# A change to a kernel

A Trainium2 kernel in raw Bass. Each change is traced through the code before it is run; then its result is given, and at the end why.

## The inputs

The reference program's inputs, by name, type and shape:

~~~text
x: float32 [2, 256, 48, 48]
L0_conv_ln_g: float32 [256]
L0_conv_ln_b: float32 [256]
L0_conv_skip_scale: float32 [1]
L0_conv_proj_W: float32 [256, 256]
L0_conv_proj_b: float32 [256]
L0_conv_in_W: float32 [64, 128]
L0_conv_conv_W: float32 [128, 1, 3, 3]
L0_conv_conv_b: float32 [128]
L0_conv_x_proj_W: float32 [4, 36, 128]
L0_conv_dt_W: float32 [4, 128, 4]
L0_conv_dt_b: float32 [4, 128]
L0_conv_A_logs: float32 [512, 16]
L0_conv_Ds: float32 [512]
L0_conv_onorm_g: float32 [128]
L0_conv_onorm_b: float32 [128]
L0_conv_out_W: float32 [128, 64]
L1_ffn_gate_w: float32 [256, 8]
L1_ffn_gate_b: float32 [8]
L1_ffn_W1: float32 [8, 256, 512]
L1_ffn_b1: float32 [8, 512]
L1_ffn_W2: float32 [8, 512, 256]
L1_ffn_b2: float32 [8, 256]
~~~

## The kernel

This version passes the check below. Parts that the changes do not touch are left out, as marked.

~~~python
import math
from contextlib import ExitStack
import concourse.bass as bass
from concourse import mybir
F32 = mybir.dt.float32
BF16 = mybir.dt.bfloat16
F32R = mybir.dt.float32r
U32 = mybir.dt.uint32
I32 = mybir.dt.int32
ALU = mybir.AluOpType
ACT = mybir.ActivationFunctionType
AX = mybir.AxisListType
B, C, H, W = 2, 256, 48, 48
L = H * W
NT = B * L
BR = 4
U = B * BR
DM = C // BR
D = 128
K = 4
R, N = 4, 16
WC = 768
NCH = L // WC
# ... lines 24 to 29 stand in the diff
NB = WC // 128
FLIP, HEAT = 10, 2
TT = 384
NTT = NT // TT
TPI = L // TT
KB = NT // 128
E, HF = 8, 512
HB = HF // 128
TILES = 2 * NT // 128 + E - 1
FAR = 8192
BROWS = 40
ROUND = 12582912.0
class Space:
    def __init__(self, nc, ctx, tag):
        self.nc, self.ctx, self.tag = nc, ctx, tag
    def sb(self, name, shape, dt=F32):
        return self.ctx.enter_context(self.nc.sbuf_tensor(f"{self.tag}_{name}", shape, dt))
    def ps(self, name, shape, dt=F32):
        return self.ctx.enter_context(self.nc.psum_tensor(f"{self.tag}_{name}", shape, dt))
    def sem(self, name):
        return self.nc.alloc_semaphore(f"{self.tag}_{name}")
def products(pe, out, highs, lows, start, stop):
    (wh, xh), (wl, xl) = highs, lows
    pe.matmul(out, wl, xh, start=start, stop=False)
    pe.matmul(out, wh, xl, start=False, stop=False)
    return pe.matmul(out, wh, xh, start=False, stop=stop)
# ... lines 56 to 64 stand in the diff
        a_log = s.sb("a_log", [D, K, N])
        a_exp = s.sb("a_exp", [D, K, N])
# ... lines 67 to 83 stand in the diff
        loads.append((keep["out_W"][:, :], w["out_W"]))
        loads.append((keep["ln_g"][:, :], w["ln_g"].rearrange("(h p) -> p h", h=2)))
        loads.append((keep["ln_b"][:, :], w["ln_b"].rearrange("(h p) -> p h", h=2)))
        loads.append((keep["proj_b"][:, :], w["proj_b"].rearrange("(h p) -> p h", h=2)))
        loads.append((keep["proj_W"][:, :, :], w["proj_W"].rearrange("(h p) n -> p h n", h=2)))
        loads.append((keep["skip"][:, :], w["skip_scale"].partition_broadcast(64)))
        loads.append((a_log[:, :, :], w["A_logs"].rearrange("(k d) n -> d k n", k=K)))
        n_loads = len(loads)
        block = ctx.enter_context(nc.Block())
        @block.sync
# ... lines 94 to 101 stand in the diff
            pool.memset(keep["ones"][:, :], 1.0).then_inc(pool_set, 1)
            pool.memset(keep["eps"][:, :], 1e-5).then_inc(pool_set, 1)
            pool.memset(keep["ln_2_20"][:, :], 20 * math.log(2.0))
            pool.memset(sel_f32[:, :, :], 0.0).then_inc(ones_set, 1)
            pool.wait_ge(ones_set, 2)
            pool.affine_select(out=keep["ident"][:, :], in_=keep["ident"][:, :], compare_op=ALU.not_equal,
                               fill=1.0, base=0, pattern=[[-1, 128]], channel_multiplier=1).then_inc(ident_set, 1)
            for part in range(2):
                pool.wait_ge(ident_set, part + 1)
                v = sel_f32[:, :, :]
                pool.affine_select(out=v, in_=v, compare_op=ALU.not_equal, fill=1.0, base=-N * part,
                                   pattern=[[-1, N], [0, 128]], channel_multiplier=1).then_inc(ident_set, 1)
            pool.wait_ge(ident_set, 3)
            pool.tensor_copy(keep["b_sel"][:, :, :], sel_f32[:, :, :])
# ... lines 116 to 150 stand in the diff
        s = Space(nc, ctx, tag)
        x = s.sb("x", [128, LN, 2, TT])
        xc = s.sb("xc", [128, LN, 2, TT])
        sq = s.sb("sq", [128, LN, 2, TT])
        sd = s.sb("sd", [128, LN, TT])
        rs = s.sb("rs", [128, LN, TT])
        ps_m = s.ps("ps_m", [128, LN, 512])
# ... lines 158 to 166 left out
        def _(sp):
            for ln in range(LN):
                sp.sem_inc(link[ln], 1)
                sp.sem_inc(gone[ln], 16)
            with sp.Fori(0, B) as b:
                with sp.Fori(0, TPI // LN) as i:
                    for ln in range(LN):
                        sp.wait_ge(link[ln], b * (STEP * TPI // LN) + i * STEP + 1)
                        sp.dma_start(x[:, ln, :, :], sv[b, i * LN + ln]).then_inc(came[ln], 16)
                    for ln in range(LN):
                        sp.wait_ge(link[ln], b * (STEP * TPI // LN) + i * STEP + STEP + 1)
# ... lines 178 to 194 left out
        def _(dve):
            with dve.Fori(0, NTT // LN) as i:
                for ln in range(LN):
                    dve.wait_ge(link[ln], i * STEP + 2)
                    mean = ps_m[:, ln, 0:TT].unsqueeze(1).to_broadcast([128, 2, TT])
                    dve.tensor_tensor(xc[:, ln, :, :], x[:, ln, :, :], mean, ALU.subtract).then_inc(link[ln], 1)
                for ln in range(LN):
                    dve.wait_ge(link[ln], i * STEP + 7)
                    inv = rs[:, ln, :].unsqueeze(1).to_broadcast([128, 2, TT])
                    dve.tensor_tensor(xc[:, ln, :, :], xc[:, ln, :, :], inv, ALU.mult).then_inc(link[ln], 1)
        @block.scalar
        def _(act):
            with act.Fori(0, NTT // LN) as i:
# ... lines 208 to 211 left out
                for ln in range(LN):
                    act.wait_ge(link[ln], i * STEP + 5)
                    act.activation(sd[:, ln, :], ps_v[:, ln, 0:TT], ACT.Ln, bias=keep["eps"][:, 0:1]).then_inc(link[ln], 1)
                for ln in range(LN):
                    act.wait_ge(link[ln], i * STEP + 6)
                    act.activation(rs[:, ln, :], sd[:, ln, :], ACT.Exp, scale=-0.5).then_inc(link[ln], 1)
                for ln in range(LN):
                    act.wait_ge(link[ln], i * STEP + 8)
                    for h in range(2):
                        last = act.activation(sq[:, ln, h, :], xc[:, ln, h, :], ACT.Identity,
                                              scale=keep["ln_g"][:, h:h + 1], bias=keep["ln_b"][:, h:h + 1])
                    last.then_inc(link[ln], 1)
def turned(x, at, size):
    return x.rearrange("p (w h) -> p h w", h=H)[:, at // W:(at + size) // W, :]
def like(x, view):
    return x if len(view.shape) == 2 else x.rearrange("p (a b) -> p a b", b=W)
# ... lines 228 to 455 stand in the diff
        ring = lambda name, n, shape=(128, WC), dt=F32: [s.sb(f"{name}{i}", list(shape), dt) for i in range(n)]
        CR, SR, PR, HR, DR, WR = 6, 2, 3, 6, 4, 2
        dd = ring("dd", 2, (128, 2, WC))
        cut = ring("cut", 2, dt=F32R)
        c_rep, b_rep = ring("c_rep", CR), ring("b_rep", SR)
        da, bu = ring("da", DR), ring("bu", SR)
        rows = ring("rows", 2, (N, WC))
        du_t = ring("du_t", 2, (128, WC + NB * N))
        warm = ring("warm", WR, (128, NB, 128))
        h, hc, y = ring("h", N), ring("hc", HR), ring("y", 2)
        ps_p = [s.ps(f"ps_p{i}", [128, 1024]) for i in range(PR)]
        ps_y = s.ps("ps_y", [128, 1024])
# ... lines 468 to 471 left out
        cut_clear, spread_done, ex_done, mult_done, bu_done, scan_done, hc_done, sum_done, y_taken = (
            s.sem(x) for x in ("cut_clear", "spread_done", "ex_done", "mult_done", "bu_done", "scan_done", "hc_done", "sum_done", "y_taken"))
# ... lines 474 to 490 left out
        def _(sp):
            def load_step(u, st, tile0):
# ... lines 493 to 495 left out
                sp.dma_start(dd[st % 2][:, :, :], P["dd"][u, k, cn]).then_inc(dd_here[st % 2], 16)
                sp.dma_start(cut[st % 2][0:2 * N, :].bitcast(F32), P["cut"][u, k, :, :, cn * WC:cn * WC + WC].rearrange("a n l -> (a n) l")).then_inc(dd_here[st % 2], 16)
# ... lines 498 to 508 left out
            def unit(u, first, last):
                for t in range(TILES):
                    st, n = divmod(t, N)
                    k, cn, _, _ = steps[st]
                    at = u * TILES + t
# ... lines 514 to 556 left out
        def _(pe):
# ... lines 558 to 582 left out
            def turn(u, t, first, last):
                slot_free(u, place(t), first, last)
                w = warm_at(t)
                pe.wait_ge(warm_done, u * NW + w + 1)
                for b in range(NB):
                    mm = pe.transpose(ps_p[place(t) % PR][:, b * 128:b * 128 + 128], warm[w % WR][:, b, :], keep["ident"][:, :])
                mm.then_inc(turned_done, 1)
# ... lines 590 to 623 left out
        def _(act):
# ... lines 625 to 634 left out
            def heat(u, t, first):
# ... lines 636 to 640 left out
                for b in range(NB):
                    at = WC + b * N + n
                    last = act.activation(warm[w % WR][:, b, :], du_t[st % 2][:, b * 128:b * 128 + 128], ACT.Identity,
                                          scale=du_t[st % 2][:, at:at + 1])
                last.then_inc(warm_done, 1)
            def unit(u, first, last):
                for t in range(TILES):
# ... lines 648 to 667 left out
                    if n in SOFT:
                        dst = ps_p[place(t) % PR][:, 0:WC]
# ... lines 670 to 676 left out
                    else:
                        dst = da[cool_at(t) % DR][:, :]
# ... lines 679 to 693 left out
        def _(dve):
# ... lines 695 to 701 left out
            def scan(u, t, first):
# ... lines 703 to 718 left out
                at = 0 if back else WC - 1
# ... lines 720 to 737 left out
        def _(pool):
            def drive(u, t, first):
                st, n = divmod(t, N)
                f = soft_at(t)
                pool.wait_ge(dd_here[st % 2], u * (48 * STEP // 2) + 48 * (st // 2) + 48)
                pool.wait_ge(b_here[f % SR], u * (16 * NS // SR) + 16 * (f // SR) + 16)
                if not (first and f < SR):
                    tile = next(x for x in range(-TILES, TILES) if x % N in SOFT and soft_at(x) == f - SR)
                    pool.wait_ge(scan_done, u * TILES + tile + 1 + 3)
                pool.tensor_tensor(bu[f % SR][:, :], dd[st % 2][:, 1, :], b_rep[f % SR][:, :], ALU.mult).then_inc(bu_done, 1)
# ... lines 748 to 770 left out
def merge_phase(nc, P, keep):
    LN = 6
    LAST = 13
    with ExitStack() as ctx:
# ... lines 775 to 777 left out
        xs = s.sb("xs", [128, 2, L])
# ... lines 779 to 817 left out
        def _(dve):
            with dve.Fori(0, U // 2) as i:
                for k in range(2):
                    dve.wait_ge(came[k], i * (16 * (K + 2)) + 16 * (K + 2))
                    for g in range(TL):
                        base = i * (2 * PU) + (k * PU + g * LAST + PU + 1)
                        for ln in range(LN):
                            at = (g * LN + ln) * TT
                            dve.wait_ge(link[ln], base)
                            dve.tensor_tensor(a[ln][:, :], y4[:, k, 0, at:at + TT], y4[:, k, 2, at:at + TT], ALU.add).then_inc(link[ln], 1)
                        for ln in range(LN):
                            at = (g * LN + ln) * TT
                            dve.wait_ge(link[ln], base + 1)
                            dve.scalar_tensor_tensor(yy[ln][:, :], xs[:, k, at:at + TT], keep["d_sum"][:, 0:1],
                                                     a[ln][:, :], ALU.mult, ALU.add).then_inc(link[ln], 1)
# ... lines 833 to 843 left out
                        for ln in range(LN):
                            at = (g * LN + ln) * TT
# ... lines 846 to 864 left out
        def _(act):
            with act.Fori(0, U // 2) as i:
                for k in range(2):
                    for g in range(TL):
# ... lines 869 to 878 left out
                        for ln in range(LN):
                            act.wait_ge(link[ln], base + 10)
                            act.activation(ya[ln][:, :], yy[ln][:, :], ACT.Identity, scale=keep["onorm_g"][:, 0:1],
                                           bias=keep["onorm_b"][:, 0:1]).then_inc(link[ln], 1)
# ... lines 883 to 902 left out
        at = lambda x, i, ln: x[:, :, bass.ds(i * (LN * TT) + ln * TT, TT)]
# ... lines 904 to 1003 left out
        hi_done, lo_done = s.sem("hi_done"), s.sem("lo_done")
# ... lines 1005 to 1072 left out
        ps_b = s.ps("ps_b", [128, LN, 512])
# ... lines 1074 to 1080 left out
        at = lambda x, i, ln: x[:, :, bass.ds(i * (LN * TT) + ln * TT, TT)]
# ... lines 1082 to 1180 left out
def gate_phase(nc, P, w, keep, xl, we):
    with ExitStack() as ctx:
        s = Space(nc, ctx, "gate")
        raw = [s.sb(f"raw{i}", [128, 2 * HF]) for i in range(2)]
        rows = s.sb("rows", [BROWS, HF + C])
        gw = s.sb("gw", [128, 2, E])
        gb = s.sb("gb", [128, E])
        xt = [s.sb(f"xt{i}", [128, 2, C]) for i in range(2)]
        small = lambda name, n=E, dt=F32: s.sb(name, [128, KB, n], dt)
        lg, top, dif = (small(n) for n in ("lg", "top", "dif"))
# ... lines 1191 to 1193 left out
        one = s.sb("one", [128, 2, KB, E])
# ... lines 1195 to 1199 left out
        ident = s.sb("ident", [128, 2, KB])
# ... lines 1201 to 1211 left out
        ps_c = s.ps("ps_c", [128, 2, 512])
        ps_r = s.ps("ps_r", [128, 2, 512])
        ps_i = s.ps("ps_i", [128, 512])
        loaded, gate_full, step_done, ex_done = s.sem("loaded"), s.sem("gate_full"), s.sem("step_done"), s.sem("ex_done")
# ... lines 1216 to 1231 left out
        def _(sp):
# ... lines 1233 to 1239 left out
            def weights(n):
                src, parts, _, _ = srcs[n]
# ... lines 1242 to 1253 left out
        def _(pool):
# ... lines 1255 to 1264 left out
            for n in range(2 * E):
                _, _, hi, lo = srcs[n]
# ... lines 1267 to 1296 left out
        def _(act):
            def cut(n):
                _, parts, hi, _ = srcs[n]
                act.wait_ge(raw_here[n % 2], 16 * (n // 2 + 1))
                act.activation(hi, raw[n % 2][:, :], ACT.Copy).then_inc(hi_cut, 1)
# ... lines 1302 to 1316 left out
        def _(dve):
            dve.wait_ge(rows_cut, 1)
            dve.tensor_tensor(we["rows"][32:32 + E, :], rows[32:32 + E, :], we["rows"][32:32 + E, :].bitcast(F32), ALU.subtract)
# ... lines 1320 to 1344 left out
            for c in range(2):
                at = iota[:, 0:KB]
# ... lines 1347 to 1377 left out
            for c in range(2):
                v = tot[:, :, c, :].rearrange("p e j -> p j e")
                last = dve.tensor_tensor(v, v, ps_r[:, c, 0:KB * E].rearrange("p (j e) -> p j e", e=E), ALU.add)
            last.then_inc(rank_done, 1)
            dve.wait_ge(rank_done, 9)
            for c in range(2):
                v = tot[:, :, c, :].rearrange("p e j -> p j e")
                last = dve.tensor_tensor(one[:, c, :, :], one[:, c, :, :], v, ALU.mult)
# ... lines 1386 to 1422 left out
            dve.tensor_copy(we["to"][:, :], ids[:, :])
def expert_phase(nc, P, keep, acc, we, out):
    with ExitStack() as ctx:
        s = Space(nc, ctx, "moe")
        ring = lambda name, n, shape, dt=F32: [s.sb(f"{name}{i}", shape, dt) for i in range(n)]
# ... lines 1428 to 1444 left out
        ov = out.rearrange("b (h p) y x -> b p h (y x)", h=2)
# ... lines 1446 to 1471 left out
        def _(sp):
# ... lines 1473 to 1476 left out
            def load(t):
                if t >= 2:
                    sp.wait_ge(both_done, BL * (t - 1))
                for c in range(2):
                    at = 1 + FAR * c + t * TT
# ... lines 1482 to 1579 left out
        def _(dve):
# ... lines 1581 to 1590 left out
            for i in range(TILES):
# ... lines 1592 to 1597 left out
                dve.tensor_tensor(v(h_lo[i % 2]), ps_t[i % 2][:, :], v(h_hi[i % 2]).bitcast(F32), ALU.subtract).then_inc(hl_done, 1)
            move_y(TILES - 1)
            def join(t):
                for a in range(BL):
                    dve.wait_ge(first_done, BL * t + a + 1)
                    v = yb[t % 2][:, 0, a, :]
                    dve.scalar_tensor_tensor(v, yb[t % 2][:, 1, a, :], we["v"][:, t * BL + a, 1:2], v, ALU.mult, ALU.add).then_inc(both_done, 1)
            def add(t):
                dve.wait_ge(acc_here, 16 * NTT)
                dve.wait_ge(back_done, t + 1)
                for h in range(2):
                    v = acc[:, h, t * TT:t * TT + TT]
                    last = dve.tensor_tensor(v, v, (ps_x if h == 0 else ps_h)[t % 2][:, 0:TT], ALU.add)
# ... lines 1611 to 1616 left out
def conv_attn_hybrid_kernel(nc, x, w0, w1, out):
    dram = lambda name, shape, dt=F32: nc.dram_tensor(name, shape, dt).ap()
    P = {
# ... lines 1620 to 1625 left out
        "z": dram("z_dram", (B, C, L)),
        "zn": dram("zn_dram", (B, C, L)),
        "x1": dram("x1_dram", (NTT, 128, 2, TT)),
        "x2": dram("x2_dram", (NTT, 128, 2, TT)),
        "xt": dram("xt_dram", (1 + NT, C)),
        "y2": dram("y2_dram", (2 * FAR + 1 + TILES * 128, C)),
    }
    with ExitStack() as ctx:
        s = Space(nc, ctx, "keep")
        shapes = {
            "ident": [128, 128], "ones_c": [128, 128], "ones": [128, 128], "eps": [128, 1], "ln_2_20": [128, 1],
            "ln_g": [128, 2], "ln_b": [128, 2], "proj_b": [128, 2], "proj_W": [128, 2, C],
# ... lines 1638 to 1645 stand in the diff
        with nc.cleanup_on_exit(), ExitStack() as mamba:
# ... lines 1647 to 1652 stand in the diff
            scan_phase(nc, P, keep)
            merge_phase(nc, P, keep)
        norm_phase(nc, "norm1", P["z"], P["zn"], keep)
        o_t = s.sb("o_t", [128, 2, NT])
        with ExitStack() as attn:
            f_hi, f_lo = (attn.enter_context(nc.sbuf_tensor(n, [128, 2, NT], F32R)) for n in ("f_hi", "f_lo"))
# ... lines 1659 to 1664 left out
        we["rows"], we["sel"] = s.sb("rows", [BROWS, HF + C], F32R), s.sb("sel", [BROWS, TILES])
# ... lines 1666 to 1686 left out
~~~

## The check

Each version is built for the chip and then run in the instruction-level simulator with its race detector on. The run must end, and the outputs must be finite and agree with the reference within bounds. A version can fail by a data race, a semaphore race, a deadlock, NaN or inf, wrong values, a read of memory that it has not written, or a refusal by the build. The simulator fills memory that was never written with NaN and refuses most reads of bytes that still belong to an earlier tile.

## Change 1, to the kernel above

~~~diff
--- before.py
+++ after.py
@@ -24,6 +24,8 @@
 HW_ = WC // 2
 STEPS = K * NCH
 PAIRS = 2
+STACK = 104
+PIECE = 512
 SOFT = (4, 12)
 WARM = (1, 3, 6, 8, 10, 13, 15)
 HARD = tuple(n for n in range(N) if n not in SOFT + WARM)
@@ -56,9 +58,8 @@
 def setup_phase(nc, P, w, keep):
     with ExitStack() as ctx:
         s = Space(nc, ctx, "setup")
-        dts_rows = s.sb("dts_rows", [R, K, D])
-        dtw_t = s.sb("dtw_t", [R, K, D])
-        bc_rows = s.sb("bc_rows", [2 * N, K, D])
+        dt_raw = s.sb("dt_raw", [STACK, K, D])
+        x_rows = s.sb("x_rows", [R + 2 * N, K, D])
         conv_taps = s.sb("conv_taps", [128, D, 9])
         in_w2 = s.sb("in_w2", [128, D])
         ds4 = s.sb("ds4", [D, K])
@@ -67,17 +68,19 @@
         sel_f32 = s.sb("sel_f32", [128, N, 128])
         ps_w = s.ps("ps_w", [128, 4, 512])
         loaded, ones_set, ident_set = s.sem("loaded"), s.sem("ones_set"), s.sem("ident_set")
-        weff_ps, bc_ps, exp_done, a_done = s.sem("weff_ps"), s.sem("bc_ps"), s.sem("exp_done"), s.sem("a_done")
-        pool_set, dve_done = s.sem("pool_set"), s.sem("dve_done")
+        bc_ps, exp_done, a_done = s.sem("bc_ps"), s.sem("exp_done"), s.sem("a_done")
+        pool_set, dt_clear, dt_here, dt_cut = s.sem("pool_set"), s.sem("dt_clear"), s.sem("dt_here"), s.sem("dt_cut")
         loads = []
-        loads.append((dts_rows[:, :, :], w["x_proj_W"][:, 0:R, :].rearrange("k c d -> c k d")))
-        loads.append((dtw_t[:, :, :], w["dt_W"].rearrange("k d r -> r k d")))
-        loads.append((bc_rows[:, :, :], w["x_proj_W"][:, R:, :].rearrange("k c d -> c k d")))
+        loads.append((x_rows[:, :, :], w["x_proj_W"].rearrange("k c d -> c k d")))
+        late = [(dt_raw[40:41, :, :], w["dt_b"].rearrange("(a k) d -> a k d", a=1))]
+        for r in range(2):
+            for at in (32, 96):
+                for k in (2 * r, 2 * r + 1):
+                    late.append((dt_raw[at + R * r:at + R * r + R, k, :], w["dt_W"][k].rearrange("d r -> r d")))
         for half in range(2):
             loads.append((in_w2[64 * half:64 * half + 64, :], w["in_W"]))
         loads.append((conv_taps[:, :, :], w["conv_W"].rearrange("d a y x -> (a d) (y x)").partition_broadcast(128)))
         loads.append((ds4[:, :], w["Ds"].rearrange("(k d) -> d k", k=K)))
-        loads.append((keep["dt_b"][:, :], w["dt_b"].rearrange("k d -> d k")))
         loads.append((keep["conv_b"][:, :], w["conv_b"].rearrange("(d a) -> d a", a=1)))
         loads.append((keep["onorm_g"][:, :], w["onorm_g"].rearrange("(d a) -> d a", a=1)))
         loads.append((keep["onorm_b"][:, :], w["onorm_b"].rearrange("(d a) -> d a", a=1)))
@@ -94,8 +97,13 @@
         def _(sp):
             for dst, src in loads:
                 sp.dma_start(dst, src, allow_slow_non_contiguous=True).then_inc(loaded, 16)
+            sp.wait_ge(dt_clear, 1)
+            for dst, src in late:
+                sp.dma_start(dst, src, allow_slow_non_contiguous=True).then_inc(dt_here, 16)
         @block.gpsimd
         def _(pool):
+            pool.memset(dt_raw[:, :, :], 0.0).then_inc(dt_clear, 1)
+            pool.memset(keep["w_bc"][:, :, :], 0.0).then_inc(pool_set, 1)
             pool.memset(keep["ident"][:, :], 0.0).then_inc(ones_set, 1)
             pool.memset(keep["ones_c"][:, :], 1.0 / C).then_inc(pool_set, 1)
             pool.memset(keep["ones_d"][:, :], 1.0 / D).then_inc(pool_set, 1)
@@ -116,35 +124,36 @@
         @block.tensor
         def _(pe):
             pe.wait_ge(loaded, 16 * n_loads)
+            pe.wait_ge(ident_set, 1)
             for k in range(K):
-                mm = pe.matmul(ps_w[:, k, 0:D], dts_rows[:, k, :], dtw_t[:, k, :], start=True, stop=True)
-            mm.then_inc(weff_ps, 1)
-            pe.wait_ge(ident_set, 1)
-            pe.wait_ge(dve_done, 1)
-            for k in range(K):
-                mm = pe.transpose(ps_w[:, k, 256:256 + 2 * N], bc_rows[:, k, :], keep["ident"][0:2 * N, 0:2 * N])
+                mm = pe.transpose(ps_w[:, k, 0:R + 2 * N], x_rows[:, k, :], keep["ident"][0:R + 2 * N, 0:R + 2 * N])
             mm.then_inc(bc_ps, 1)
         @block.scalar
         def _(act):
             act.wait_ge(loaded, 16 * n_loads)
             act.activation(a_exp[:, :, :], a_log[:, :, :], ACT.Exp).then_inc(exp_done, 1)
+            act.wait_ge(dt_here, 16 * len(late))
+            act.activation(keep["w_dt"][:, :, :], dt_raw[:, :, :], ACT.Copy).then_inc(dt_cut, 1)
         @block.vector
         def _(dve):
-            dve.wait_ge(weff_ps, 1)
-            dve.tensor_copy(keep["w_eff"][:, :, :], ps_w[:, :, 0:D]).then_inc(dve_done, 1)
             dve.wait_ge(exp_done, 1)
             dve.wait_ge(pool_set, 4)
+            dve.wait_ge(pool_set, 5)
             dve.tensor_scalar(keep["a_neg"][:, :, :], a_exp[:, :, :], -1.0, None, ALU.mult).then_inc(a_done, 1)
-            for dy in range(3):
+            for dx in range(3):
                 for half in range(2):
                     p = slice(64 * half, 64 * half + 64)
-                    dve.tensor_tensor(keep["w_pair"][p, dy, :], in_w2[p, :], conv_taps[p, :, 3 * dy + half], ALU.mult)
-                dve.tensor_tensor(keep["w_one"][:, dy, :], in_w2[0:64, :], conv_taps[0:64, :, 3 * dy + 2], ALU.mult)
+                    dve.tensor_tensor(keep["w_pair"][p, dx, :], in_w2[p, :], conv_taps[p, :, 3 * half + dx], ALU.mult)
+                dve.tensor_tensor(keep["w_one"][:, dx, :], in_w2[0:64, :], conv_taps[0:64, :, 6 + dx], ALU.mult)
             dve.tensor_reduce(keep["d_sum"][:, :], ds4[:, :], AX.X, ALU.add)
             dve.wait_ge(bc_ps, 1)
-            for r in range(2):
-                dve.tensor_copy(keep["w_bc"][:, :, :].rearrange("d p (b r n) -> d r p b n", b=2, r=2)[:, r],
-                                ps_w[:, 2 * r:2 * r + 2, 256:256 + 2 * N].rearrange("d p (b n) -> d p b n", b=2))
+            for p in range(PAIRS):
+                for k in range(2):
+                    d = p + 2 * k
+                    for to, at, n in ((N * k, R, N), (2 * N + R * k, 0, R), (4 * N + N * k, R + N, N)):
+                        dve.tensor_copy(keep["w_bc"][:, p, to:to + n], ps_w[:, d, at:at + n])
+            dve.wait_ge(dt_cut, 1)
+            dve.tensor_tensor(keep["w_dt_lo"][:, :, :], dt_raw[0:64, :, :], keep["w_dt"][0:64, :, :].bitcast(F32), ALU.subtract)
 def norm_phase(nc, tag, src, dst, keep):
     LN = 6
     with ExitStack() as ctx:
@@ -228,228 +237,275 @@
 def delta_phase(nc, P, keep):
     with ExitStack() as ctx:
         s = Space(nc, ctx, "delta")
-        pad = s.sb("pad", [128, 2, H + 2, W + 2])
-        xs = [s.sb(f"xs{i}", [128, L]) for i in range(2)]
+        img = [s.sb(f"img{i}", [128, L + 2 * W]) for i in range(2)]
+        xs = [s.sb(f"xs{i}", [128, L]) for i in range(3)]
         xt = [s.sb(f"xt{i}", [128, L]) for i in range(2)]
-        ring = lambda name: [s.sb(f"{name}{i}", [128, WC]) for i in range(3)]
-        mag, pos, lg, dm = ring("mag"), ring("pos"), ring("lg"), ring("dm")
-        dd = [s.sb(f"dd{i}", [128, 2, WC]) for i in range(3)]
-        bc = [s.sb(f"bc{i}", [4 * N, L]) for i in range(2)]
-        b_hi = [s.sb(f"b_hi{i}", [2 * N, L], F32R) for i in range(2)]
-        b_lo = [s.sb(f"b_lo{i}", [2 * N, L], F32R) for i in range(2)]
-        ps_a = [s.ps(f"ps_a{i}", [128, 2, 512]) for i in range(3)]
-        ps_b = s.ps("ps_b", [4 * N, 512])
-        ps_c = s.ps("ps_c", [128, 512])
-        cleared, x_done, xt_done = s.sem("cleared"), s.sem("x_done"), s.sem("xt_done")
-        img_here = [s.sem("img_here0"), s.sem("img_here1")]
-        xs_out = [s.sem("xs_out0"), s.sem("xs_out1")]
-        a_full, b_full, b_taken, c_full, c_taken = (s.sem(x) for x in ("a_full", "b_full", "b_taken", "c_full", "c_taken"))
-        mag_done, ex_done, lg_done, hi_done = (s.sem(x) for x in ("mag_done", "ex_done", "lg_done", "hi_done"))
-        dm_done, co_done, sm_done, delta_done = (s.sem(x) for x in ("dm_done", "co_done", "sm_done", "delta_done"))
-        du_done, lo_done = s.sem("du_done"), s.sem("lo_done")
-        dd_out = [s.sem(f"dd_out{i}") for i in range(3)]
+        bc = [s.sb(f"bc{i}", [6 * N, L]) for i in range(2)]
+        cut = [s.sb(f"cut{i}", [STACK, L], F32R) for i in range(2)]
+        mag = [s.sb(f"mag{i}", [128, PIECE]) for i in range(3)]
+        de = [s.sb(f"de{i}", [128, 2 * L]) for i in range(2)]
+        du = [s.sb(f"du{i}", [128, 2 * L]) for i in range(2)]
+        ps_a = [s.ps(f"ps_a{i}", [128, PIECE]) for i in range(3)]
+        ps_e = [s.ps(f"ps_e{i}", [128, PIECE]) for i in range(3)]
+        ps_b = s.ps("ps_b", [128, PIECE])
+        ps_c = s.ps("ps_c", [128, PIECE])
+        cleared, ones_set, xs_ready, xt_ready = s.sem("cleared"), s.sem("ones_set"), s.sem("xs_ready"), s.sem("xt_ready")
+        img_here = [s.sem(f"img_here{i}") for i in range(2)]
+        xs_out = [s.sem(f"xs_out{i}") for i in range(3)]
         bc_out = [s.sem(f"bc_out{i}") for i in range(2)]
+        dd_out = [s.sem(f"dd_out{i}") for i in range(2)]
+        a_full, b_full, c_full, c_taken = (s.sem(x) for x in ("a_full", "b_full", "c_full", "c_taken"))
+        even_taken, odd_taken, hi_done, lo_done = (s.sem(x) for x in ("even_taken", "odd_taken", "hi_done", "lo_done"))
+        mag_done, ex_done, dm_done, co_done, v_done = (s.sem(x) for x in ("mag_done", "ex_done", "dm_done", "co_done", "v_done"))
+        ln_done, de_done, du_done = (s.sem(x) for x in ("ln_done", "de_done", "du_done"))
         block = ctx.enter_context(nc.Block())
-        UP = U // 2
-        Q = STEPS
+        G = U * PAIRS
+        IG = 2 * L // PIECE
+        CG = 2 * NCH
+        LOGS = 3
+        SLOTS = (0, 1, 3, 4, 6, 7)
         src = P["xn"].rearrange("b (r c) l -> (b r) c l", r=BR)
-        halves = lambda x: x[:, :].rearrange("p (a b) -> p a b", a=2)
-        order = [(p + 2 * r, c) for p in range(PAIRS) for r in range(2) for c in range(NCH)]
         bcd = P["bc"].rearrange("u (r p) b n l -> u p b r n l", p=PAIRS)
         cutd = P["cut"].rearrange("u (r p) a n l -> u p a r n l", p=PAIRS)
+        def spans(i):
+            lo, hi = i * PIECE, i * PIECE + PIECE
+            if hi <= L or lo >= L:
+                return [(lo // L, lo % L, 0, PIECE)]
+            return [(0, lo, 0, L - lo), (1, 0, L - lo, PIECE)]
+        def blocks_for(i):
+            return min(TPI, -(-min(L, i * PIECE + PIECE) // TT))
+        def conv_block(g, i):
+            u, p = divmod(g, PAIRS)
+            unit = u + 1 if p == 0 else u + 2
+            return (unit, (3 if p == 0 else 0) + i // 3) if unit < U else None
+        def proj_block(g, i):
+            return (g + 1, SLOTS.index(i)) if i in SLOTS and g + 1 < G else None
         @block.sync
         def _(sp):
-            def load_image(n, k):
-                img = src[n].rearrange("c (h w) -> c h w", h=H)
-                for half in range(2):
-                    sp.dma_start(pad[64 * half:64 * half + 64, k, 1:H + 1, 1 - half:W + 1 - half], img).then_inc(img_here[k], 16)
-            def keep_bc(u, unit, p):
-                sp.wait_ge(b_taken, unit * Q + 6 * p + 6 + 1)
+            def load_image(u):
+                if u >= 2:
+                    sp.wait_ge(c_full, TPI * (u - 2) + TPI)
+                sp.dma_start(img[u % 2][0:64, W:W + L], src[u]).then_inc(img_here[u % 2], 16)
+                sp.dma_start(img[u % 2][64:128, 0:L], src[u]).then_inc(img_here[u % 2], 16)
+            def store_xs(u):
+                sp.wait_ge(xs_ready, u + 1)
+                sp.dma_start(P["xs"][u], xs[u % 3][:, :]).then_inc(xs_out[u % 3], 16)
+            def store_bc(g):
+                u, p = divmod(g, PAIRS)
+                sp.wait_ge(even_taken, 3 * g + 3)
+                sp.wait_ge(lo_done, TPI * g + TPI)
                 for b in range(2):
-                    sp.dma_start(bcd[u, p, b], bc[p][32 * b:32 * b + 32, :]).then_inc(bc_out[p], 16)
-                sp.wait_ge(lo_done, unit * PAIRS + p + 1)
-                for a, cut in enumerate((b_hi, b_lo)):
-                    sp.dma_start(cutd[u, p, a], cut[p][:, :].bitcast(F32)).then_inc(bc_out[p], 16)
-            def pair(i, last):
-                for k in range(2):
-                    unit = i * 2 + k
-                    sp.wait_ge(x_done, unit + 1)
-                    sp.dma_start(P["xs"][i * 2 + k], xs[k][:, :]).then_inc(xs_out[k], 16)
-                    if not last:
-                        load_image(i * 2 + (k + 2), k)
-                    for q, (d, c) in enumerate(order):
-                        t = k * Q + q
-                        sp.wait_ge(du_done, unit * Q + q + 2)
-                        sp.dma_start(P["dd"][i * 2 + k, d, c], dd[t % 3][:, :, :]).then_inc(dd_out[t % 3], 16)
-                        if q == 8:
-                            keep_bc(i * 2 + k, unit, 0)
-                    keep_bc(i * 2 + k, unit, 1)
+                    sp.dma_start(bcd[u, p, b], bc[g % 2][64 * b:64 * b + 32, :]).then_inc(bc_out[g % 2], 16)
+                for a in range(2):
+                    sp.dma_start(cutd[u, p, a], cut[g % 2][64 * a:64 * a + 32, :].bitcast(F32)).then_inc(bc_out[g % 2], 16)
+            def store_dd(g):
+                u, p = divmod(g, PAIRS)
+                for j in range(CG):
+                    r, c = divmod(j, NCH)
+                    sp.wait_ge(du_done, CG * g + j + 1)
+                    for k, x in enumerate((de, du)):
+                        sp.dma_start(P["dd"][u, p + 2 * r, c, :, k, :], x[g % 2][:, j * WC:j * WC + WC]).then_inc(dd_out[g % 2], 16)
             sp.wait_ge(cleared, 1)
+            load_image(0)
+            load_image(1)
+            store_xs(0)
+            load_image(2)
+            store_bc(0)
+            for g in range(G):
+                u, p = divmod(g, PAIRS)
+                if g:
+                    store_dd(g - 1)
+                if g + 1 < G:
+                    store_bc(g + 1)
+                if p == 0 and u + 1 < U:
+                    store_xs(u + 1)
+                    if u + 3 < U:
+                        load_image(u + 3)
+            store_dd(G - 1)
             for k in range(2):
-                load_image(k, k)
-            with sp.Fori(0, UP - 1) as i:
-                pair(i, False)
-            pair(UP - 1, True)
+                sp.wait_ge(dd_out[k], 32 * CG * (G // 2))
+                sp.wait_ge(bc_out[k], 64 * (G // 2))
             for k in range(3):
-                sp.wait_ge(dd_out[k], 16 * (U * Q // 3) + 16)
-            for k in range(2):
-                sp.wait_ge(bc_out[k], 64 * U + 64)
-                sp.wait_ge(xs_out[k], 16 * UP + 16)
+                sp.wait_ge(xs_out[k], 16 * ((U + 2 - k) // 3))
         @block.tensor
         def _(pe):
-            def convolve(unit, k, t):
+            def convolve(unit, t, first, last):
                 o = ps_c[:, 0:TT]
+                ov = o.rearrange("p (r w) -> p r w", w=W)
+                iv = img[unit % 2][:, :].rearrange("p (r w) -> p r w", w=W)
                 r0 = t * (TT // W)
-                pe.wait_ge(c_taken, unit * TPI + t + 1)
-                for dy in range(3):
-                    rows = slice(r0 + dy, r0 + dy + TT // W)
-                    pe.matmul(o, keep["w_pair"][:, dy, :], pad[:, k, rows, 0:W], start=dy == 0, stop=False)
-                    mm = pe.matmul(o, keep["w_one"][:, dy, :], pad[0:64, k, rows, 2:W + 2], start=False, stop=dy == 2)
-                mm.then_inc(c_full, 1)
-            def pair(i, last):
-                for k in range(2):
-                    unit = i * 2 + k
-                    pe.wait_ge(x_done, unit + 1)
-                    for q, (d, c) in enumerate(order):
-                        x = xs[k] if q < 6 else xt[k]
-                        if q == 6:
-                            pe.wait_ge(xt_done, unit + 1)
-                        pe.wait_ge(delta_done, unit * Q + q + 1)
-                        for h in range(2):
-                            at = c * WC + h * HW_
-                            mm = pe.matmul(ps_a[(k * Q + q) % 3][:, h, 0:HW_], keep["w_eff"][:, d, :], x[:, at:at + HW_], start=True, stop=True)
-                        mm.then_inc(a_full, 1)
-                        pe.wait_ge(b_taken, unit * Q + q + 1)
-                        at = (q % 6) * HW_
-                        pe.matmul(ps_b[:, 0:HW_], keep["w_bc"][:, q // 6, :], x[:, at:at + HW_], start=True, stop=True).then_inc(b_full, 1)
-                        if q % 2 == 1 and not (last and k):
-                            if q == 1:
-                                pe.wait_ge(img_here[(k + 1) % 2], i * 32 + 32 * k + 32)
-                            convolve(unit + 1, (k + 1) % 2, q // 2)
-            pe.wait_ge(img_here[0], 32)
+                RB = TT // W
+                if first == 0:
+                    if t == 0:
+                        pe.wait_ge(img_here[unit % 2], 32 * (unit // 2) + 32)
+                    pe.wait_ge(c_taken, unit * TPI + t)
+                taps = [(dx, one) for dx in (1, 0, 2) for one in range(2)]
+                for n in range(first, last):
+                    dx, one = taps[n]
+                    a, b = max(0, 1 - dx), min(W, W + 1 - dx)
+                    if one:
+                        lhs, rows, x = keep["w_one"][:, dx, :], slice(r0 + 2, r0 + 2 + RB), iv[0:64]
+                    else:
+                        lhs, rows, x = keep["w_pair"][:, dx, :], slice(r0, r0 + RB), iv
+                    mm = pe.matmul(ov[:, :, a:b], lhs, x[:, rows, a + dx - 1:b + dx - 1], start=n == 0, stop=n == 5)
+                if last == 6:
+                    mm.then_inc(c_full, 1)
+            def project(g, b):
+                u, p = divmod(g, PAIRS)
+                m = TPI * g + b
+                if b == 0:
+                    if p == 0:
+                        pe.wait_ge(xs_ready, u + 1)
+                    else:
+                        pe.wait_ge(xt_ready, u + 1)
+                if m:
+                    pe.wait_ge(lo_done, m)
+                    pe.wait_ge(even_taken, (m + 1) // 2)
+                x = xs[u % 3] if p == 0 else xt[u % 2]
+                pe.matmul(ps_b[0:6 * N, 0:TT], keep["w_bc"][:, p, :], x[:, b * TT:b * TT + TT], start=True, stop=True).then_inc(b_full, 1)
+            def expand(g, i):
+                n = g * IG + i
+                pe.wait_ge(hi_done, TPI * g + blocks_for(i))
+                pe.wait_ge(lo_done, TPI * g + blocks_for(i))
+                if n >= 3:
+                    pe.wait_ge(v_done, n - 2)
+                for r, at, a, b in spans(i):
+                    d = g % PAIRS + 2 * r
+                    pe.matmul(ps_a[n % 3][:, a:b], keep["w_dt"][:, d, :], cut[g % 2][:, at:at + b - a], start=True, stop=False)
+                    mm = pe.matmul(ps_a[n % 3][:, a:b], keep["w_dt_lo"][:, d, :], cut[g % 2][0:64, at:at + b - a], start=False, stop=True)
+                mm.then_inc(a_full, 1)
             for t in range(TPI):
-                convolve(0, 0, t)
-            with pe.Fori(0, UP - 1) as i:
-                pair(i, False)
-            pair(UP - 1, True)
+                convolve(0, t, 0, 6)
+            for t in range(3):
+                convolve(1, t, 0, 6)
+            pe.wait_ge(ones_set, 2)
+            for b in range(TPI):
+                project(0, b)
+            for g in range(G):
+                for i in range(IG):
+                    expand(g, i)
+                    if proj_block(g, i):
+                        project(*proj_block(g, i))
+                    if conv_block(g, i) and i % 3:
+                        convolve(*conv_block(g, i), 3 * (i % 3) - 3, 3 * (i % 3))
         @block.scalar
         def _(act):
-            def silu(unit, k):
-                act.wait_ge(c_taken, unit * TPI + TPI + 1)
-                act.activation(xs[k][:, :], xs[k][:, :], ACT.Silu, bias=keep["conv_b"][:, 0:1]).then_inc(x_done, 1)
-            def log(unit, k, q):
-                j = (k * Q + q) % 3
-                act.wait_ge(dm_done, unit * Q + q + 1)
-                act.activation(lg[j][:, :], dm[j][:, :], ACT.Ln, bias=1.0).then_inc(lg_done, 1)
-            def cut(unit, p):
-                act.wait_ge(b_taken, unit * Q + 6 * p + 6 + 1)
-                act.wait_ge(bc_out[p], unit * 64 + 64)
-                act.activation(b_hi[p][:, :], bc[p][0:2 * N, :], ACT.Copy).then_inc(hi_done, 1)
-            def pair(i, last):
-                for k in range(2):
-                    unit = i * 2 + k
-                    for q, (d, c) in enumerate(order):
-                        j = (k * Q + q) % 3
-                        act.wait_ge(a_full, unit * Q + q + 1)
-                        act.activation(halves(mag[j]), ps_a[j][:, :, 0:HW_], ACT.Abs, bias=keep["dt_b"][:, d:d + 1]).then_inc(mag_done, 1)
-                        act.activation(halves(pos[j]), ps_a[j][:, :, 0:HW_], ACT.Relu, bias=keep["dt_b"][:, d:d + 1]).then_inc(mag_done, 1)
-                        act.wait_ge(mag_done, unit * (2 * Q) + 2 * q + 2)
-                        act.activation(ps_a[j][:, :, 0:HW_], halves(mag[j]), ACT.Exp, scale=-1.0).then_inc(ex_done, 1)
-                        if q % 3 == 2:
-                            for r in range(q - 2, q + 1):
-                                log(unit, k, r)
-                        if q == 8:
-                            cut(unit, 0)
-                    cut(unit, 1)
-                    if not (last and k):
-                        silu(unit + 1, (k + 1) % 2)
-            for k in range(2):
-                act.sem_inc(xs_out[k], 16)
-                act.sem_inc(bc_out[k], 64)
-            for k in range(3):
-                act.sem_inc(dd_out[k], 16)
-            silu(0, 0)
-            with act.Fori(0, UP - 1) as i:
-                pair(i, False)
-            pair(UP - 1, True)
+            def silu(u):
+                act.wait_ge(c_taken, TPI * u + TPI)
+                act.activation(xs[u % 3][:, :], xs[u % 3][:, :], ACT.Silu, bias=keep["conv_b"][:, 0:1]).then_inc(xs_ready, 1)
+            def take_block(g, b):
+                m = TPI * g + b
+                act.wait_ge(b_full, m + 1)
+                if b == 0 and g >= 2:
+                    act.wait_ge(bc_out[g % 2], 64 * (g // 2))
+                    act.wait_ge(a_full, IG * (g - 1))
+                if m % 2 == 0:
+                    act.activation(bc[g % 2][:, b * TT:b * TT + TT], ps_b[0:6 * N, 0:TT], ACT.Copy).then_inc(even_taken, 1)
+                act.activation(cut[g % 2][0:40, b * TT:b * TT + TT], ps_b[0:40, 0:TT], ACT.Copy).then_inc(hi_done, 1)
+            def magnitude(n):
+                act.wait_ge(a_full, n + 1)
+                act.activation(mag[n % 3][:, :], ps_a[n % 3][:, :], ACT.Abs).then_inc(mag_done, 1)
+            def log(g, r):
+                act.wait_ge(co_done, IG * g + 3 * r + 3)
+                x = du[g % 2][:, r * 3 * PIECE:(r + 1) * 3 * PIECE]
+                act.activation(x, x, ACT.Ln, bias=1.0).then_inc(ln_done, 1)
+            silu(0)
+            act.wait_ge(ones_set, 2)
+            for b in range(TPI):
+                take_block(0, b)
+            magnitude(0)
+            for g in range(G):
+                for i in range(IG):
+                    n = g * IG + i
+                    if n + 1 < G * IG:
+                        magnitude(n + 1)
+                    act.wait_ge(mag_done, n + 1)
+                    if n >= 3:
+                        act.wait_ge(co_done, n - 2)
+                    act.activation(ps_e[n % 3][:, :], mag[n % 3][:, :], ACT.Exp, scale=-1.0).then_inc(ex_done, 1)
+                    if i + 1 < IG and proj_block(g, i + 1):
+                        take_block(*proj_block(g, i + 1))
+                    if i == IG - 1 and g + 1 < G and proj_block(g + 1, 0):
+                        take_block(*proj_block(g + 1, 0))
+                for r in range(LOGS):
+                    log(g, r)
+                if g % PAIRS == 0 and g // PAIRS + 1 < U:
+                    silu(g // PAIRS + 1)
         @block.vector
         def _(dve):
-            def take_conv(unit, k, t):
+            def take_conv(unit, t):
+                if t == 0 and unit >= 3:
+                    dve.wait_ge(xs_out[unit % 3], 16 * (unit // 3))
+                    dve.wait_ge(du_done, CG * (PAIRS * (unit - 3) + 1))
+                    dve.wait_ge(xt_ready, unit - 2)
                 dve.wait_ge(c_full, unit * TPI + t + 1)
-                dve.tensor_copy(xs[k][:, t * TT:t * TT + TT], ps_c[:, 0:TT]).then_inc(c_taken, 1)
-            def correct(unit, k, q):
-                j = (k * Q + q) % 3
-                dve.wait_ge(dm_done, unit * Q + q + 1)
-                x = ps_a[j][:, :, 0:HW_]
-                dve.tensor_tensor(x, x, halves(dm[j]), ALU.subtract).then_inc(co_done, 1)
-            def add_log(unit, k, q):
-                j = (k * Q + q) % 3
-                dve.wait_ge(lg_done, unit * Q + q + 1)
-                dve.wait_ge(co_done, unit * Q + q + 1)
-                x = ps_a[j][:, :, 0:HW_]
-                dve.tensor_tensor(x, x, halves(lg[j]), ALU.add).then_inc(sm_done, 1)
-            def end(i, unit, k, q):
-                j = (k * Q + q) % 3
-                dve.wait_ge(sm_done, unit * Q + q + 1)
-                dve.wait_ge(dd_out[j], i * (16 * 2 * Q // 3) + 16 * ((k * Q + q) // 3) + 16)
-                dve.tensor_tensor(halves(dd[j][:, 0, :]), ps_a[j][:, :, 0:HW_], halves(pos[j]), ALU.add).then_inc(delta_done, 1)
-            def pair(i, last):
-                for k in range(2):
-                    unit = i * 2 + k
-                    def take_bc(q):
-                        p, at = q // 6, (q % 6) * HW_
-                        dve.wait_ge(b_full, unit * Q + q + 1)
-                        if q % 6 == 0:
-                            dve.wait_ge(bc_out[p], unit * 64 + 64)
-                        dve.tensor_copy(bc[p][:, at:at + HW_], ps_b[:, 0:HW_]).then_inc(b_taken, 1)
-                    for q in range(Q):
-                        j = (k * Q + q) % 3
-                        dve.wait_ge(ex_done, unit * Q + q + 1)
-                        dve.tensor_scalar(halves(dm[j]), ps_a[j][:, :, 0:HW_], 1.0, -1.0, ALU.add, ALU.add).then_inc(dm_done, 1)
-                        take_bc(q)
-                        if q % 2 == 1 and not (last and k):
-                            if q == 1:
-                                n = (k + 1) % 2
-                                dve.wait_ge(xs_out[n], i * 16 + 16 * k + 16)
-                                dve.wait_ge(du_done, unit * Q + 1)
-                            take_conv(unit + 1, (k + 1) % 2, q // 2)
-                        correct(unit, k, q)
-                        if q % 3 == 2:
-                            for r in range(q - 2, q + 1):
-                                add_log(unit, k, r)
-                                if r > q - 2:
-                                    end(i, unit, k, r - 1)
-                            end(i, unit, k, q)
-            dve.memset(pad[:, :, :, :], 0.0).then_inc(cleared, 1)
-            dve.sem_inc(delta_done, 3)
-            dve.sem_inc(du_done, 1)
-            dve.sem_inc(b_taken, 1)
-            dve.sem_inc(c_taken, 1)
+                dve.tensor_copy(xs[unit % 3][:, t * TT:t * TT + TT], ps_c[:, 0:TT]).then_inc(c_taken, 1)
+            def take_block(g, b):
+                m = TPI * g + b
+                dve.wait_ge(hi_done, m + 1)
+                if m % 2:
+                    dve.tensor_copy(bc[g % 2][:, b * TT:b * TT + TT], ps_b[0:6 * N, 0:TT]).then_inc(odd_taken, 1)
+                at = slice(b * TT, b * TT + TT)
+                dve.tensor_tensor(cut[g % 2][64:STACK, at], ps_b[0:40, 0:TT], cut[g % 2][0:40, at].bitcast(F32), ALU.subtract).then_inc(lo_done, 1)
+            for k in range(2):
+                dve.memset(img[k][:, :], 0.0)
+            for k in range(2):
+                last = dve.memset(cut[k][32:64, :].bitcast(F32), 1.0)
+                last.then_inc(ones_set, 1)
+            last = dve.memset(mag[0][:, 0:1], 0.0)
+            last.then_inc(cleared, 1)
             for t in range(TPI):
-                take_conv(0, 0, t)
-            with dve.Fori(0, UP - 1) as i:
-                pair(i, False)
-            pair(UP - 1, True)
+                take_conv(0, t)
+            for t in range(3):
+                take_conv(1, t)
+            for b in range(TPI):
+                take_block(0, b)
+            for g in range(G):
+                for i in range(IG):
+                    n = g * IG + i
+                    at = slice(i * PIECE, i * PIECE + PIECE)
+                    if i == 0 and g >= 2:
+                        dve.wait_ge(dd_out[g % 2], 32 * CG * (g // 2))
+                    dve.wait_ge(ex_done, n + 1)
+                    dve.tensor_scalar(du[g % 2][:, at], ps_e[n % 3][:, :], 1.0, -1.0, ALU.add, ALU.add).then_inc(dm_done, 1)
+                    if i + 1 < IG and proj_block(g, i + 1):
+                        take_block(*proj_block(g, i + 1))
+                    if i == IG - 1 and g + 1 < G and proj_block(g + 1, 0):
+                        take_block(*proj_block(g + 1, 0))
+                    dve.wait_ge(dm_done, n + 1)
+                    dve.tensor_tensor(de[g % 2][:, at], ps_e[n % 3][:, :], du[g % 2][:, at], ALU.subtract).then_inc(co_done, 1)
+                    if conv_block(g, i) and i % 3 == 2:
+                        take_conv(*conv_block(g, i))
+                    dve.wait_ge(co_done, n + 1)
+                    dve.scalar_tensor_tensor(de[g % 2][:, at], ps_a[n % 3][:, :], 0.0, de[g % 2][:, at], ALU.max, ALU.add).then_inc(v_done, 1)
         @block.gpsimd
         def _(pool):
-            def lower(unit, p):
-                pool.wait_ge(hi_done, unit * PAIRS + p + 1)
-                pool.tensor_tensor(b_lo[p][:, :], bc[p][0:2 * N, :], b_hi[p][:, :].bitcast(F32), ALU.subtract).then_inc(lo_done, 1)
-            with pool.Fori(0, UP) as i:
-                for k in range(2):
-                    unit = i * 2 + k
-                    pool.wait_ge(x_done, unit + 1)
-                    for q, (d, c) in enumerate(order):
-                        t = k * Q + q
-                        x = xs[k] if q < 6 else xt[k]
-                        pool.wait_ge(delta_done, unit * Q + q + 1 + 3)
-                        pool.tensor_tensor(dd[t % 3][:, 1, :], dd[t % 3][:, 0, :], x[:, c * WC:c * WC + WC], ALU.mult).then_inc(du_done, 1)
-                        if q == 0:
-                            pool.tensor_copy(xt[k][:, :].rearrange("p (w h) -> p w h", h=H),
-                                             xs[k][:, :].rearrange("p (h w) -> p w h", h=H)).then_inc(xt_done, 1)
-                        if q == 8:
-                            lower(unit, 0)
-                    lower(unit, 1)
+            def turn(u):
+                pool.wait_ge(xs_ready, u + 1)
+                if u >= 2:
+                    pool.wait_ge(b_full, TPI * (PAIRS * (u - 2) + 2))
+                pool.tensor_copy(xt[u % 2][:, :].rearrange("p (w h) -> p w h", h=H),
+                                 xs[u % 3][:, :].rearrange("p (h w) -> p w h", h=H)).then_inc(xt_ready, 1)
+            def add_log(g, j):
+                at = slice(j * WC, j * WC + WC)
+                pool.wait_ge(ln_done, LOGS * g + j // 2 + 1)
+                pool.wait_ge(v_done, IG * g + (j * WC + WC - 1) // PIECE + 1)
+                pool.tensor_tensor(de[g % 2][:, at], de[g % 2][:, at], du[g % 2][:, at], ALU.add).then_inc(de_done, 1)
+            def drive(g, j):
+                u, p = divmod(g, PAIRS)
+                at, c = slice(j * WC, j * WC + WC), j % NCH
+                x = xs[u % 3] if p == 0 else xt[u % 2]
+                pool.wait_ge(de_done, CG * g + j + 1)
+                pool.tensor_tensor(du[g % 2][:, at], de[g % 2][:, at], x[:, c * WC:c * WC + WC], ALU.mult).then_inc(du_done, 1)
+            turn(0)
+            for g in range(G):
+                for j in range(CG + 1):
+                    if j < CG:
+                        add_log(g, j)
+                    if j:
+                        drive(g, j - 1)
+                if g % PAIRS == 0 and g // PAIRS + 1 < U:
+                    turn(g // PAIRS + 1)
 def scan_phase(nc, P, keep):
     with ExitStack() as ctx:
         s = Space(nc, ctx, "scan")
@@ -1638,8 +1694,8 @@
         }
         scan_shapes = {
             "ones_d": [128, 128], "a_neg": [D, K, N],
-            "w_eff": [128, K, D], "w_bc": [128, PAIRS, 4 * N], "w_pair": [128, 3, D], "w_one": [DM, 3, D],
-            "dt_b": [D, K], "conv_b": [D, 1], "onorm_g": [D, 1], "onorm_b": [D, 1], "out_W": [D, DM], "d_sum": [D, 1],
+            "w_bc": [128, PAIRS, 6 * N], "w_pair": [128, 3, D], "w_one": [DM, 3, D],
+            "conv_b": [D, 1], "onorm_g": [D, 1], "onorm_b": [D, 1], "out_W": [D, DM], "d_sum": [D, 1],
             "skip": [DM, 1],
         }
         keep = {name: s.sb(name, shape) for name, shape in shapes.items()}
@@ -1647,6 +1703,8 @@
             m = Space(nc, mamba, "layer0")
             keep |= {name: m.sb(name, shape) for name, shape in scan_shapes.items()}
             keep["b_sel"] = m.sb("b_sel", [128, N, 128], F32R)
+            keep["w_dt"] = m.sb("w_dt", [STACK, K, D], F32R)
+            keep["w_dt_lo"] = m.sb("w_dt_lo", [64, K, D], F32R)
             setup_phase(nc, P, w0, keep)
             norm_phase(nc, "norm0", x.rearrange("b c y x -> b c (y x)"), P["xn"], keep)
             delta_phase(nc, P, keep)
~~~

### Trace

1. The diff, hunk by hunk.
 - Constants: `STACK = 104`, `PIECE = 512`.
 - Setup tiles: `dt_raw` [104,K,D] and `x_rows` [36,K,D] replace three tiles. The semaphores become `dt_clear`, `dt_here`, `dt_cut`, and the `late` loads are new.
 - Setup bodies: two new pool memsets, 36-row transposes into `ps_w`, a Copy into `w_dt`, taps indexed by `dx`, twelve copies into `w_bc`, and the `w_dt_lo` subtract.
 - `delta_phase` is rewritten: tiles `img`, `xs`, `xt`, `bc`, `cut`, `mag`, `de`, `du`; banks `ps_a`, `ps_e`, `ps_b`, `ps_c`; all five queues.
 - Keep tiles: `w_bc` widens to 6N, `w_eff` and `dt_b` go, `w_dt` and `w_dt_lo` arrive.

2. Setup order. Do the partial loads into `dt_raw` race with its memset? `sp.wait_ge(dt_clear, 1)` precedes them. `late` holds 1 + 2*2*2 = 9 entries, on disjoint rows or `k`. ACT waits `16 * len(late)` = 144, the full total, and DVE waits `dt_cut`. `w_bc` is cleared on the pool and counted in `pool_set`. Four older increments plus this one make 5, and DVE waits for 5. This closes.

3. Setup values. `w_bc` columns are 0:32 for B, 32:40 for dt, 64:96 for C, and 40:64 stay zero. `cut` rows 0:40 are high parts, rows 40:64 hold 1.0, and rows 64:104 are low parts. `w_dt` has dt weights on rows 32:40 and 96:104 and the bias on row 40. For direction d = p + 2r, rows 32+4r onward are the ones loaded for k in (2r, 2r+1), so the stack gives the projection plus bias. `w_dt_lo` covers rows 0:64. No mismatch appears.

4. Convolution. `img` has 50 rows; the lower half holds image row r-1 and the upper half row r. Output row y takes the pair from row y (dy 0 and 1) and the single from row y+2 (dy 2), matching taps `3 * half + dx` and `6 + dx`. The first matmul, dx=1, covers columns 0:48 with `start`, so the clipped dx=0 (1:48) and dx=2 (0:47) accumulate on bits already set. `ps_c` is a bank of its own, so splitting the group between other matmuls is harmless.

5. Space. PSUM takes 3 + 3 + 1 + 1 = 8 banks, all there are. SBUF bytes for the phase are 19200 + 27648 + 18432*3 + 6144 + 36864*2 = 182016. The keep tiles add about 20.7 KB, for roughly 202.8 KB against about 212.9 KB. That is about 10 KB clear.

6. Operand legality. `cut[64:STACK]` is written from PSUM rows 0:40 and SBUF rows 0:40, so each instruction has one PSUM input and one SBUF input. The `scalar_tensor_tensor` reads `ps_a` and `de`, again one of each. The pool touches only SBUF. Every matmul output stays within one bank.

7. Ring reuse. Is `cut[g % 2]` overwritten early? `act.wait_ge(a_full, IG * (g - 1))` and `bc_out` at `64 * (g // 2)` cover expand(g-2) and its four stores. `de` and `du` reuse waits for `32 * CG * (g // 2)` on `dd_out`, which is two DMAs for each of six j. `xs` reuse waits for the store, drive and turn of unit-3. These close.

8. Projection handshake, first groups. IG = 4608/512 = 9 and TPI = 6. `proj_block(g, i)` returns (g+1, SLOTS.index(i)) for i in 0, 1, 3, 4, 6, 7. PE's prologue runs `project(0, b)` for b 0..5, so m = 0..5. ACT and DVE take exactly those six, leaving `b_full` = 6, `hi_done` = 6, `lo_done` = 6, `even_taken` = 3 and `odd_taken` = 3.

9. PE at g=0. i=0: `expand(0, 0)` needs `blocks_for(0)` = 2 blocks, which are there. Then `project(1, 0)` has m = 6, waits `lo_done` >= 6 and `even_taken` >= 3, and passes; its pair p=1 wait is `xt_ready` >= 1, given by `turn(0)`. `b_full` becomes 7. i=1: `expand(0, 1)` needs 3 blocks and passes. Then `project(1, 1)` has m = 7 and waits `lo_done` >= 7 and `even_taken` >= 4.

10. Who takes block m = 6, that is (1, 0)? ACT after its prologue does `magnitude(0)`. At g=0, i=0 it runs `magnitude(1)`, which needs `a_full` >= 2 and is satisfied, then the Exp, then `if i + 1 < IG and proj_block(g, i + 1): take_block(...)`. That names proj_block(0, 1) = (1, 1), m = 7. Slot 0 of a group is taken only by `if i == IG - 1 and g + 1 < G and proj_block(g + 1, 0)`, which at g=0 gives proj_block(1, 0) = (2, 0). Block (1, 0) comes from proj_block(0, 0), and nothing in the ACT code names it: the prologue stops at `take_block(0, b)`.

11. DVE, checked for the same block. Its prologue takes only (0, b). At g=0, i=0 it issues the `tensor_scalar` and then `take_block(1, 1)`, which waits `hi_done` >= 8. It names (1, 0) nowhere either.

12. Values at the stop. ACT in `take_block(1, 1)` waits `b_full` >= 8 while the value is 7. Only `project(1, 1)` on PE can raise it, and that waits `lo_done` >= 7 at value 6. `lo_done` rises only on DVE, which waits `hi_done` >= 8 at value 6, and `hi_done` rises only on ACT. This is a closed cycle of three in-order queues, with no other incrementer for these semaphores and no dependence on timing.

13. Could a fault come earlier in this phase? The memset of `mag[0][:, 0:1]` precedes the DVE `take_block` calls whose `lo_done` gates `a_full`, so ACT's write to `mag[0]` is ordered after it. In `ps_b`, DVE reads after `hi_done`, and ACT is strict FIFO by the Trainium skill ("PSUM — Partial Sum Buffer"), so the even copy has also ended. `ps_a` and `ps_e` are single-bank tiles handed over by `a_full` and `ex_done`. Nothing is found before the stop.

14. Weighing. Setup, convolution, layout and ring reuse hold. The one fault is the missing take of block (1, 0), met in the first group on every schedule. The forecast is a hang in `delta_phase`, with PE, ACT and DVE waiting on each other. The residual doubt is a builder objection to some operand, for which no printed line gives grounds.

Verdict before the run: it deadlocks (chance of passing: 3 in 100).

### Result

The version deadlocked.

~~~text
DeadlockException: Deadlock detected!
simulate(): machine quiescent with 25 timeline(s) still parked — deadlock:
  core 0 I-2300: parked on SemWait { wait: SyncWait { sync_type: semaphore, id: 142, ant_name: Some("delta_b_full"), wait_mode: sem_ge_imm, wait_value: Some(8), wait_reg: None }, receive_overhead_ns: 8 }
  core 0 I-3413: parked on SemWait { wait: SyncWait { sync_type: semaphore, id: 147, ant_name: Some("delta_hi_done"), wait_mode: sem_ge_imm, wait_value: Some(8), wait_reg: None }, receive_overhead_ns: 7 }
[cut]
~~~

## Trying a fix

Steps 10 to 12 found it: the parked `delta_b_full` and `delta_hi_done` waits for 8 are both `take_block(1, 1)`. Slot 0 needs a take at every group head; a take at `IG - 1` would also precede the `silu` that `project(2, 0)` awaits, so it moves.

~~~diff
--- before.py
+++ after.py
@@ -416,4 +416,6 @@
             magnitude(0)
             for g in range(G):
+                if proj_block(g, 0):
+                    take_block(*proj_block(g, 0))
                 for i in range(IG):
                     n = g * IG + i
@@ -426,6 +428,4 @@
                     if i + 1 < IG and proj_block(g, i + 1):
                         take_block(*proj_block(g, i + 1))
-                    if i == IG - 1 and g + 1 < G and proj_block(g + 1, 0):
-                        take_block(*proj_block(g + 1, 0))
                 for r in range(LOGS):
                     log(g, r)
@@ -462,4 +462,6 @@
                 take_block(0, b)
             for g in range(G):
+                if proj_block(g, 0):
+                    take_block(*proj_block(g, 0))
                 for i in range(IG):
                     n = g * IG + i
@@ -471,6 +473,4 @@
                     if i + 1 < IG and proj_block(g, i + 1):
                         take_block(*proj_block(g, i + 1))
-                    if i == IG - 1 and g + 1 < G and proj_block(g + 1, 0):
-                        take_block(*proj_block(g + 1, 0))
                     dve.wait_ge(dm_done, n + 1)
                     dve.tensor_tensor(de[g % 2][:, at], ps_e[n % 3][:, :], du[g % 2][:, at], ALU.subtract).then_inc(co_done, 1)
~~~

ACT and DVE now take (1, 0) before the first pieces, so `lo_done` reaches 7 and `project(1, 1)` runs. At g=1 the take of (2, 0) follows `take_conv(1, 5)` and `silu(1)`, so `xs_ready` reaches 2 before ACT waits for `b_full` 13. Block order and counts stay the same, and no tile is added. The remaining risk is a race or wrong value in later groups or phases that the stop hid; the waits traced there close. Chance of passing: 82 in 100.

The patched version passed the check.

The pass confirms that the four edits together cure the hang in the simulator; the patched version was not run on a chip. No run tested moving the take apart from adding (1, 0). "Every group head" is too wide: `if proj_block(g, 0)` skips the last group. "Before the first pieces" does not hold on ACT, where `magnitude(0)` still reads the first piece before the take of (1, 0). The number of takes does not stay the same either: ACT and DVE each take one block more, (1, 0), while the wait formulas are unchanged. The early take before the logs is given up. By the code it could stay at odd g, with one take of (1, 0) before the loops and the takes of (2, 0), (4, 0) and so on left at the heads of the odd groups; that is untried.

## Why change 1 failed

The deciding rule comes from the code: each projected block needs one take on ACT and one on DVE, in block order. Before the change, PE and DVE walked the same `q`, and DVE ran `take_bc(q)` for each product, so none lacked a taker. The cycle uses plain in-order waits with no other incrementer, so a chip would hang too (not run).

The trace in hindsight. The forecast was right, and steps 10 to 12 decided it. Step 14 calls the missing take "the one fault", which is too narrow: at g=0 the code also places the take of (2, 0) ahead of `silu(1)`, a wait that the first stop hid and that no run showed alone. The result settles the doubt about a build refusal: the version reached the simulator. The deadlock run says nothing about later ring reuse, which the patched version shares and passes in the simulator.

To carry over. When a software pipeline hands blocks over by a slot table and a consumer looks one slot ahead, list the blocks that the prologue and first group produce beside those that each consumer names, especially slot 0 of the second group. Then check that no look-ahead take stands before the work on its own queue that the block waits for.
